# Image-token block with gated linear attention, routed low-rank projections and softmax attention

A Trainium2 kernel in raw Bass, and a series of changes to it. Each change is traced through the code, then its result is given.

Five engine programs run side by side and are ordered only by counted semaphores. The first half gathers image patches at three scales, normalises them and runs gated linear attention in two chunks of 128 tokens, with `qm`, `Vp` and `A` held in `arena`. The second half reuses `arena` as `stack`, which holds fp16 high and low parts of queries and keys, plus a row 64 that carries the negated maxima and ones. Softmax attention then runs over 48 pairs of image and head: `key_scores` fills a PSUM bank, `probs` writes a slot of `pT`, and `weighted_values` accumulates into banks 3 to 5. The remaining matmuls of this stage form the list `WORK`, laid out by `plan()` over `START` and the steps of `USES`, and alternate between banks 6 and 7.

## The inputs

The reference program's inputs, by name, type and shape:

~~~text
x: float32 [4, 3, 64, 64]
cls_tok: float32 [1, 1, 192]
L0_tok_W0: float32 [64, 48]
L0_tok_b0: float32 [64]
L0_tok_W1: float32 [64, 192]
L0_tok_b1: float32 [64]
L0_tok_W2: float32 [64, 768]
L0_tok_b2: float32 [64]
L0_tok_Wf: float32 [192, 192]
L0_tok_bf: float32 [192]
L0_tok_idx0: int32 [4096]
L0_tok_idx1: int32 [1024]
L0_tok_idx2: int32 [256]
L0_attn_Wq: float32 [192, 96]
L0_attn_Wk: float32 [192, 96]
L0_attn_Wv: float32 [192, 192]
L0_attn_Wgk1: float32 [192, 16]
L0_attn_Wgk2: float32 [16, 96]
L0_attn_bgk2: float32 [96]
L0_attn_Wg: float32 [192, 192]
L0_attn_o_norm_w: float32 [16]
L0_attn_Wo: float32 [192, 192]
L0_ffn_W_qkv: float32 [576, 192]
L0_ffn_b_qkv: float32 [576]
L0_ffn_W_gate: float32 [8, 192]
L0_ffn_b_gate: float32 [8]
L0_ffn_A: float32 [8, 16, 192]
L0_ffn_B_lora: float32 [8, 576, 16]
L0_ffn_W_proj: float32 [192, 192]
L0_ffn_b_proj: float32 [192]
~~~

## The kernel

This version passes the check below. Parts that the changes do not touch are left out, as marked.

~~~python
from contextlib import ExitStack
import numpy as np
import concourse.bass as bass
from concourse import mybir
F32 = mybir.dt.float32
F16 = mybir.dt.float16
I32 = mybir.dt.int32
U32 = mybir.dt.uint32
ALU = mybir.AluOpType
ACT = mybir.ActivationFunctionType
AX = mybir.AxisListType
B, IMG, CH = 4, 64, 3
D, H = 192, 12
HALF = D // 2
HK, HV = D // 2 // H, D // H
HD = D // H
E = 64
GP = 16
NTOK = IMG * IMG // GP
TS = 128
NC = NTOK // TS
T = NTOK + 1
NT1, NT2 = NTOK // 4, NTOK // 16
NEXP, RANK = 8, 16
NR = NEXP * RANK
CW = B * TS
BANK = 512
EPS = 1e-5
GATE_NORM = 16.0
Q_SCALE = float(HK) ** -0.5
ATT_SCALE = float(HD) ** -0.5
LORA_SCALE = 32.0 / RANK
HH = H // 2
PACKS = {
# ... lines 35 to 44 left out
ROWS = {"p128": 128, "p96": 96, "p65": 65}
def offsets(pack):
    at, n = {}, 0
    for name, cols in PACKS[pack]:
        at[name] = (n, cols)
        n += cols
    return at, n
PAIRS = B * H
LAG = 2
BANKS = H // 4
STEPS = PAIRS + 5
START = []
USES = [[] for _ in range(STEPS)]
RAWS = [[] for _ in range(STEPS)]
DIVIDES = [[] for _ in range(STEPS)]
def plan():
    for i in range(B):
        qk = [(i, ("qk", m)) for m in range(4)]
        maxima = [(i, ("max", c, hd)) for hd in range(H) for c in range(NC)]
        last = [(i, ("mT",)), (i, ("ck",)), (i, ("cs",))]
        first = H * (i - 1)
        if i == 0:
            START.extend(qk + [(0, ("vc",)), (0, ("v",)), (0, ("cq",))] + [(1, ("qk", m)) for m in range(4)] + [(1, ("cq",))]
                         + maxima + last)
        else:
            if i > 1:
                for k, use in enumerate(qk):
                    USES[first - 3 + k // 2].append(use)
                USES[first - 1].append((i, ("cq",)))
            for k, use in enumerate(maxima):
                USES[first + 1 + k // 3].append(use)
            USES[first + 3].append((i, ("v",)))
            for k, use in enumerate(last):
                USES[first + 9 + k].append(use)
        for b in range(BANKS):
            done = H * i + 4 * b + 4 + LAG
            late = i == B - 1 and b == BANKS - 1
            RAWS[done].append((i, b))
            USES[done + (0 if late else 1)].insert(0, (i, ("den", b)))
            DIVIDES[done + (1 if late else 2)].append((i, b))
        USES[H * i + H + LAG + (1 if i == B - 1 else 3)].insert(0, (i, ("proj",)))
    USES[STEPS - 1].append((B - 1, ("pc",)))
plan()
WORK = START + [use for uses in USES for use in uses]
def work_index(i, key):
    return WORK.index((i, key))
def work_bank(i, key):
    return 6 + work_index(i, key) % 2
def freed(n):
    return sum(key[0] != "den" for _, key in WORK[:n + 1])
def dens(n):
    return sum(key[0] == "den" for _, key in WORK[:n + 1])
def build(nc, pix0, pix1, pix2, index, ones, p128, p96, p65, out):
    n_cols = {p: offsets(p)[1] for p in PACKS}
    with ExitStack() as ctx:
        def sb(name, shape, dt=F32):
            return ctx.enter_context(nc.sbuf_tensor(name, shape, dt))
        packed = {p: sb(p + "_sb", [ROWS[p], n_cols[p]]) for p in PACKS}
        def w(pack, name, rows=None):
            a, n = offsets(pack)[0][name]
            return packed[pack][0:rows or ROWS[pack], a:a + n]
# ... lines 106 to 153 left out
        M = sb("M", [HALF, 12, D])
# ... lines 155 to 177 left out
        def early(shape):
            n = int(np.prod(shape[1:]))
            t = shared[0:shape[0], place[0]:place[0] + n]
            place[0] += n
            return t
        late_place = [0]
        def late(shape, dt=F32):
            n = int(np.prod(shape[1:]))
            words = n if dt == F32 else n // 2
            t = shared[0:shape[0], late_place[0]:late_place[0] + words]
            late_place[0] += words
            return t if dt == F32 else t.bitcast(dt)
# ... lines 190 to 194 left out
        Eq = early([HALF, CW])
        Ek = early([HALF, CW])
        decay = sb("decay", [HALF, NC, 3, B])
        qt = early([HALF, NC * CW]).rearrange("p (c n) -> p c n", c=NC)
        kt = early([HALF, NC * CW]).rearrange("p (c n) -> p c n", c=NC)
        arena = sb("arena", [128, B * 2 * H * T // 2])
        qm = arena[0:HALF, 0:H * CW].rearrange("p (h c) -> p h c", h=H)
        Vp = arena[:, H * CW:H * CW + NC * B * H * 32].rearrange("p (c b h e) -> p c b h e", c=NC, b=B, h=H)
        A = arena[:, H * CW + NC * B * H * 32:H * CW + NC * B * H * 32 + 16 * TS].rearrange("p (n h t) -> p n h t", n=4, h=4)
        stack = arena[:, :].bitcast(F16).rearrange("p (b s h t) -> p b s h t", b=B, s=2, h=H)
        Sc = sb("Sc", [HALF, NC, B, D])
        S1 = sb("S1", [HALF, B, D])
        ktok = sb("ktok", [128, B, HALF])
        NORMW = 2 * CW + 2 * 4
        def norm_buf():
            t = early([HALF, NORMW])
            return [t[:, 0:2 * CW].rearrange("p (i n) -> p i n", i=2)] * NC + [t[:, 2 * CW:NORMW].rearrange("p (i n) -> p i n", i=2)]
        g_log, g_abs, g_raw, g_w, o_sq, o_ln, yT = (norm_buf() for _ in range(7))
        GW = NEXP + NR
# ... lines 214 to 222 left out
        qk_lo = late([HALF, 2, 4, T], F16).rearrange("p (a m t) -> p a m t", a=2, m=4)
        cls_qk = sb("cls_qk", [HALF, 2, 2, 2, H], F16)
        x_rep = sb("x_rep", [HALF, 2, H])
        w_rep = sb("w_rep", [NR, H])
        v2 = late([128, 2, 2, H, 32]).rearrange("p (a c h e) -> p a c h e", a=2, c=2, h=H)
        v_cls = late([HALF, H * 32]).rearrange("p (h e) -> p h e", h=H)
        mx = sb("mx", [128, 2, 2, H])
        mx_cls = sb("mx_cls", [H, 2])
        neg_m = T1t[0:H].rearrange("p a b n -> p (a b n)")[:, 0:T].bitcast(F16).rearrange("p (a t) -> p a t", a=2)
        pT = late([128, 4, 2, T]).rearrange("p (n c t) -> p n c t", n=4, c=2)
        p_cls = late([HALF, 2, T]).rearrange("p (a t) -> p a t", a=2)
        s_clsk = late([H, T])
        s_clsq = late([128, 2 * H * NC]).rearrange("p (a h c) -> p a h c", a=2, h=H)
        p_clsq = late([128, 2 * H * NC]).rearrange("p (a h c) -> p a h c", a=2, h=H)
        raw = late([128, BANKS, T]).rearrange("p (a t) -> p a t", a=BANKS)
        den_r = late([128, 2, T]).rearrange("p (a t) -> p a t", a=2)
        oT = late([128, 2, BANKS, T]).rearrange("p (b a t) -> p b a t", b=2, a=BANKS)
        oT_cls = late([128, BANKS * B]).rearrange("p (a b) -> p a b", a=BANKS)
        res = late([128, NC, B, D]).rearrange("p (c b n) -> p c b n", c=NC, b=B)
        res_cls = G2[0:B, 0, :]
        fin = h
        fin_cls = G2[0:B, 1, :]
        PS = ctx.enter_context(nc.psum_tensor("PS", [128, 8, BANK], F32))
        bounce = nc.dram_tensor("bounce", (B, 2, 4 * HALF, T), F16, kind="Internal").ap()
        NAMES = (
            "weights_a weights_b weights_c idx_loaded gathered_coarse gathered0 gathered1 dve_chain act_chain "
            "cls_cols pads_zero perm_done moments_done rstd_done xh_done cls_T xT_cls_evac bias_done bias_evac M_done "
            "M_evac Wgk_done Wgk_evac cls_proj cls_qk_evac S0_done o_cls g_read g_log g_logsig o_square "
            "ms_done o_log weight_log weight y_done wo_done h1_done coarse_T T2_evac T1_evac Z_done Z1_evac Z2_evac "
            "T0_done T0_evac h_mm h_evac xh_T xT_evac_a xT_evac_v z_done z_read z_log Gc_done decays "
            "q_done k_done qt_done kt_done qm_done v_done v_evac Sin_done sc_done A_done av_done kT_done kT_evac "
            "kv_done S1_done g_done xT2_evac ga_done logits_sub logits_exp disp_done aw_done aw_T wT_evac "
            "reps_done work_full work_free qk_hi_done bounced_out bounced stacked cls_qk_done sT_done p_done "
            "pv_done raw_done den_log den_rec p_cls_in p_cls_done s_clsq_in p_clsq_done p_col_done neg_m_done neg_m_stacked "
            "ones_stacked rows_zero oT_done res_done fin_done stored"
        ).split()
        s = {n: ctx.enter_context(nc.semaphore(n)) for n in NAMES}
        block = ctx.enter_context(nc.Block())
        SC_BANKS = (0, 3, 6, 7)
        NG = B * (H // 4)
        o_ps = PS[0:HALF, 1:3, :]
        NORM = {
            2: (PS[0:HALF, 2, 0:8].rearrange("p (i n) -> p i n", i=2), PS[0:HALF, 4, 0:8].rearrange("p (i n) -> p i n", i=2),
                PS[0:HALF, 3, 0:8].rearrange("p (i n) -> p i n", i=2)),
# ... lines 267 to 269 left out
        TURN = {2: 1, 0: 2, 1: 3}
        def padded(t):
            return bass.AP(t.tensor, t.offset, [list(t.ap[0]), [64, H // 2], [48, 2], [1, HV]])
        def heads(t):
            return t.rearrange("p (a e v) -> p a e v", a=H // 2, e=2)
        def bc(t, shape):
            return t.to_broadcast(shape)
        @block.sync
        def _(sp):
            n128, n96, n65 = (offsets(p)[0] for p in ("p128", "p96", "p65"))
            sp.dma_start(idx[:, :], index).then_inc(s["idx_loaded"], 16)
            a = n128["interp1"][0]
            sp.dma_start(packed["p128"][:, 0:a], p128[:, 0:a]).then_inc(s["weights_a"], 16)
            b = n65["interp2"][0]
            sp.dma_start(packed["p65"][:, 0:b], p65[:, 0:b]).then_inc(s["weights_a"], 16)
            c = n96["W_ga"][0]
            sp.dma_start(packed["p96"][:, 0:c], p96[:, 0:c]).then_inc(s["weights_b"], 16)
            sp.dma_start(packed["p128"][:, a:], p128[:, a:]).then_inc(s["weights_b"], 16)
            sp.dma_start(packed["p65"][:, b:], p65[:, b:]).then_inc(s["weights_c"], 16)
            sp.dma_start(packed["p96"][:, c:], p96[:, c:]).then_inc(s["weights_c"], 16)
            def store(i):
                sp.wait_ge(s["fin_done"], i + 1)
                sp.dma_start(out[i, 1:T, :].rearrange("(c t) n -> t c n", c=NC), fin[:, :, i, :]).then_inc(s["stored"], 16)
            def negated_maxima(i):
                sp.wait_ge(s["neg_m_done"], i + 1)
                sp.dma_start(stack[64:65, i, 0], neg_m[:, i % 2, :]).then_inc(s["neg_m_stacked"], 16)
            for i in range(B):
                for part, t in ((0, qk_hi), (1, qk_lo)):
                    if part == 0:
                        sp.wait_ge(s["qk_hi_done"], 4 * (i + 1))
                    else:
                        sp.wait_ge(s["bounced_out"], i + 1)
                    sp.dma_start(bounce[i, part].rearrange("(m p) c -> p m c", m=4), t[:, i % 2]).then_inc(s["bounced"], 16)
                if i >= 2:
                    negated_maxima(i - 1)
                sp.wait_ge(s["bounced"], 32 * (i + 1))
                for side, parts in ((0, (0, 0, 1, 1)), (1, (0, 1, 0, 1))):
                    for slot, part in enumerate(parts):
                        src = bounce[i, part, side * D:(side + 1) * D, :].rearrange("(h d) c -> d h c", d=HD)
                        sp.dma_start(stack[HD * slot:HD * (slot + 1), i, side], src).then_inc(s["stacked"], 16)
                if i == 0:
                    sp.wait_ge(s["rows_zero"], 1)
                    sp.dma_start(stack[64:65, :, 1], ones).then_inc(s["ones_stacked"], 16)
                elif i == 1:
                    negated_maxima(0)
            negated_maxima(B - 1)
            for i in range(B - 1):
                store(i)
            store(B - 1)
            sp.wait_ge(s["fin_done"], B + 1)
            sp.dma_start(out[:, 0, :], fin_cls).then_inc(s["stored"], 16)
            sp.wait_ge(s["stored"], 16 * (B + 1))
        @block.gpsimd
        def _(pool):
            pool.wait_ge(s["idx_loaded"], 16)
            def gather(dst, table, col, sem):
                pool.indirect_dma_start(dst, None, table, bass.IndirectOffsetOnAxis(ap=idx[:, col:col + 1].bitcast(U32), axis=0)
                                        ).then_inc(s[sem], 16)
            for k in range(2):
                gather(G2[:, k, :], pix2, k, "gathered_coarse")
            for k in range(8):
                gather(G1[:, k, :], pix1, 2 + k, "gathered_coarse")
            for c in range(NC):
                for j in range(GP):
                    gather(G0[:, c, j, :], pix0, 10 + c * GP + j, f"gathered{c}")
            pool.wait_ge(s["av_done"], 2 * NG)
            pool.wait_ge(s["S1_done"], B)
            pool.memset(arena[64:128, :], 0.0).then_inc(s["rows_zero"], 1)
            pool.wait_ge(s["rows_zero"], 1)
            pool.wait_ge(s["weights_b"], 32)
            pool.wait_ge(s["h1_done"], 1 + 2 * NC)
            pool.tensor_tensor(res_cls, h1_cls[:, :], b_proj[0:B, :], ALU.add).then_inc(s["res_done"], 1)
            for c in range(NC):
                for i in range(B):
                    pool.tensor_tensor(res[:, c, i, :], h1[:, c, i, :], b_proj, ALU.add).then_inc(s["res_done"], 1)
            for n in range(PAIRS):
                i, hd = n // H, n % H
                if hd == 0:
                    pool.wait_ge(s["p_clsq_done"], i + 1)
                if n >= 4:
                    pool.wait_ge(s["pv_done"], n - 3)
                pool.tensor_copy(pT[:, n % 4, :, 0], p_clsq[:, i % 2, hd, :]).then_inc(s["p_col_done"], 1)
        @block.scalar
        def _(act):
            chain = [0]
            def link(ins):
                chain[0] += 1
                ins.then_inc(s["act_chain"], 1)
                act.wait_ge(s["act_chain"], chain[0])
            def layer_norm(k, rows, n):
                act.wait_ge(s["moments_done"], k + 1)
                link(act.activation(ln_var[0:rows, k, 0:n], moments[0:rows, k, 0:n, 1], ACT.Ln,
                                    bias=eps[0:rows], scale=1.0))
                act.activation(rstd[0:rows, k, 0:n], ln_var[0:rows, k, 0:n], ACT.Exp, scale=-0.5
                               ).then_inc(s["rstd_done"], 1)
            def gate_parts(j):
                _, g_psum, _ = NORM[j]
                if j == 1:
                    act.wait_ge(s["y_done"], 2)
                act.activation(g_raw[j], g_psum, ACT.Copy).then_inc(s["g_read"], 1)
                act.wait_ge(s["g_read"], TURN[j])
                link(act.activation(g_abs[j], g_raw[j], ACT.Abs))
                link(act.activation(g_abs[j], g_abs[j], ACT.Exp, scale=-1.0))
                act.activation(g_abs[j], g_abs[j], ACT.Ln, bias=1.0).then_inc(s["g_log"], 1)
            def norm(j):
                o_psum, _, ms_psum = NORM[j]
                t = TURN[j]
                act.activation(o_sq[j], o_psum, ACT.Square).then_inc(s["o_square"], 1)
                act.wait_ge(s["ms_done"], t)
                act.activation(o_ln[j], ms_psum, ACT.Ln, bias=eps[0:HALF], scale=1.0).then_inc(s["o_log"], 1)
                act.wait_ge(s["weight_log"], t)
                act.activation(o_sq[j], g_w[j], ACT.Exp).then_inc(s["weight"], 1)
            def route(k, rows, n, slot_g):
                act.wait_ge(s["logits_sub"], k + 1)
                act.activation(pr[0:rows, slot_g, 0, 0:n, :], pr[0:rows, slot_g, 0, 0:n, :], ACT.Exp).then_inc(s["logits_exp"], 1)
            act.preload_act_table_set("natural_log_exp_and_others")
            act.wait_ge(s["weights_a"], 32)
# ... lines 387 to 402 left out
            def tokens(c):
                act.wait_ge(s["T0_done"], c + 1)
                act.activation(T0t[:, c], PS[0:HALF, 4, 0:2 * TS].rearrange("p (a n) -> p a n", a=2), ACT.Copy).then_inc(s["T0_evac"], 1)
                layer_norm(2 + c, 128, B)
                act.wait_ge(s["xh_T"], c + 1)
                if c:
                    act.wait_ge(s["v_done"], 2 * c)
                    act.wait_ge(s["k_done"], c)
                    act.wait_ge(s["g_done"], c)
                act.activation(xT[:, 0, :], PS[0:HALF, 7, :], ACT.Copy).then_inc(s["xT_evac_a"], 1)
            def decays(c):
                act.wait_ge(s["z_done"], c + 1)
                act.activation(zm[:, :], PS[0:HALF, 3, :], ACT.Identity, bias=b_gk, scale=1.0).then_inc(s["z_read"], 1)
                act.wait_ge(s["z_read"], c + 1)
                link(act.activation(za[:, :], zm[:, :], ACT.Abs))
# ... lines 418 to 420 left out
                if c:
                    act.wait_ge(s["qt_done"], c)
                    act.wait_ge(s["kt_done"], c)
                act.activation(Eq[:, :], Gc[:, :], ACT.Exp, scale=1.0 / GATE_NORM).then_inc(s["decays"], 1)
                act.activation(Ek[:, :], Gc[:, :], ACT.Exp, scale=-1.0 / GATE_NORM).then_inc(s["decays"], 1)
                by_image = Gs[:, :].rearrange("p (b t) -> p b t", b=B)
                about = Gc[:, :].rearrange("p (b t) -> p b t", b=B)
                act.activation(decay[:, c, 0, :], by_image[:, :, TS // 2 - 1], ACT.Exp, scale=1.0 / GATE_NORM)
                act.activation(decay[:, c, 1, :], about[:, :, TS - 1], ACT.Exp, scale=1.0 / GATE_NORM)
                act.activation(decay[:, c, 2, :], by_image[:, :, TS - 1], ACT.Exp, scale=1.0 / GATE_NORM).then_inc(s["decays"], 1)
            def values(c):
                for i in range(B):
                    act.wait_ge(s["v_done"], 2 * c + i // 2 + 1)
                    if c == 0 and i == 0:
                        act.wait_ge(s["pads_zero"], 1)
                    v = PS[:, 6 + i // 2, (i % 2) * D:(i % 2 + 1) * D]
                    act.activation(padded(Vp[:, c, i]), heads(v), ACT.Copy).then_inc(s["v_evac"], 1)
            def project(c):
                decays(c)
                act.wait_ge(s["g_done"], c + 1)
                gate_parts(c)
                values(c)
# ... lines 443 to 446 left out
            tokens(1)
            act.wait_ge(s["av_done"], NG)
            norm(0)
            project(1)
            act.wait_ge(s["av_done"], 2 * NG)
            def chunk_in(c):
                if c == 0:
# ... lines 454 to 469 left out
            def high_part(i, m):
                    act.wait_ge(s["work_full"], work_index(i, ("qk", m)) + 1)
                    if i >= 2 and m == 0:
                        act.wait_ge(s["bounced"], 32 * (i - 1))
                    act.activation(qk_hi[:, i % 2, m, :], PS[0:HALF, work_bank(i, ("qk", m)), 0:T], ACT.Identity,
                                   bias=b_qk[:, m:m + 1], scale=1.0).then_inc(s["qk_hi_done"], 1)
            def cls_probs(i):
                act.wait_ge(s["p_cls_in"], i + 1)
                act.wait_ge(s["pads_zero"], 2)
                if i >= 2:
                    act.wait_ge(s["pv_done"], H * (i - 1))
                act.activation(p_cls[0:H, i % 2, :], s_clsk[:, :], ACT.Exp, scale=ATT_SCALE).then_inc(s["p_cls_done"], 1)
            def cls_query_probs(i):
                act.wait_ge(s["s_clsq_in"], i + 1)
                if i >= 2:
                    act.wait_ge(s["p_col_done"], H * (i - 1))
                act.activation(p_clsq[:, i % 2], s_clsq[:, i % 2], ACT.Exp, scale=ATT_SCALE).then_inc(s["p_clsq_done"], 1)
            def probs(n):
                act.wait_ge(s["sT_done"], n + 1)
                if n >= 4:
                    act.wait_ge(s["pv_done"], n - 3)
                act.activation(pT[:, n % 4, :, 1:T], PS[:, n % 3, :].rearrange("p (c t) -> p c t", c=NC), ACT.Exp, scale=ATT_SCALE
                               ).then_inc(s["p_done"], 1)
            def denominators(i, b):
                r = BANKS * i + b
                act.wait_ge(s["work_full"], work_index(i, ("den", b)) + 1)
                if r >= 2:
                    act.wait_ge(s["oT_done"], r - 1)
                act.activation(den_r[:, r % 2, :], PS[:, work_bank(i, ("den", b)), 0:T], ACT.Ln).then_inc(s["den_log"], 1)
                act.wait_ge(s["den_log"], r + 1)
                act.activation(den_r[:, r % 2, :], den_r[:, r % 2, :], ACT.Exp, scale=-1.0).then_inc(s["den_rec"], 1)
            def reads(uses):
                for i, key in uses:
                    if key[0] == "qk":
                        high_part(i, key[1])
                    elif key == ("ck",):
                        cls_probs(i)
                    elif key == ("cs",):
                        cls_query_probs(i)
                    elif key[0] == "den":
                        denominators(i, key[1])
# ... lines 511 to 516 left out
        def _(dve):
            chain = [0]
            def link(ins):
                chain[0] += 1
                ins.then_inc(s["dve_chain"], 1)
                dve.wait_ge(s["dve_chain"], chain[0])
            def copy_then(out_, in_, sem):
                dve.tensor_copy(out_, in_).then_inc(s[sem], 1)
            def layer_norm(k, rows, tiles):
# ... lines 526 to 533 left out
                for i, t in enumerate(tiles):
                    last = dve.tensor_scalar(xh[k][0:rows, i, :], t, moments[0:rows, k, i, 0:1], rstd[0:rows, k, i:i + 1],
                                             ALU.subtract, ALU.mult)
                last.then_inc(s["xh_done"], 1)
            def gate_logsig(j):
                dve.wait_ge(s["g_log"], TURN[j])
                if j == 1:
                    dve.wait_ge(s["weight_log"], 2)
                dve.scalar_tensor_tensor(g_log[j], g_raw[j], 0.0, g_abs[j], ALU.min, ALU.subtract).then_inc(s["g_logsig"], 1)
            def norm(j):
                o_psum, _, _ = NORM[j]
                t = TURN[j]
                dve.wait_ge(s["o_log"], t)
                dve.wait_ge(s["g_logsig"], t)
                dve.scalar_tensor_tensor(g_w[j], o_ln[j], -0.5, g_log[j], ALU.mult, ALU.add).then_inc(s["weight_log"], 1)
                dve.wait_ge(s["weight"], t)
                link(dve.scalar_tensor_tensor(g_w[j], g_raw[j], o_norm, o_sq[j], ALU.mult, ALU.mult))
                dve.tensor_tensor(yT[j], o_psum, g_w[j], ALU.mult).then_inc(s["y_done"], 1)
# ... lines 552 to 588 left out
                def wide(x):
                    return x.unsqueeze(2).to_broadcast([rows, n, NEXP])
# ... lines 591 to 620 left out
            def routed_psum(slot_g):
                if slot_g == 2:
                    return [PS[0:B, 3, 0:GW]]
                return [PS[:, 6 + i // 2, (i % 2) * GW:(i % 2 + 1) * GW] for i in range(B)]
# ... lines 625 to 654 left out
            def project(c):
# ... lines 656 to 672 left out
                if c:
                    dve.wait_ge(s["sc_done"], NG * c)
                for hd in range(H):
                    dve.tensor_scalar(qm[:, hd, :], qt[:, c, :], headcol[:, hd:hd + 1], None, ALU.mult).then_inc(s["qm_done"], 1)
                dve.wait_ge(s["decays"], 3 * c + 3)
                for i in range(B):
# ... lines 679 to 681 left out
            def scores(c):
                for g in range(NG):
                    n = NG * c + g
                    dve.wait_ge(s["sc_done"], n + 1)
                    if n >= 4:
                        dve.wait_ge(s["av_done"], n - 3)
                    sc = PS[:, SC_BANKS[n % 4], :].rearrange("p (h t) -> p h t", h=4)
                    dve.tensor_tensor(A[:, n % 4], sc, causal.unsqueeze(1).to_broadcast([128, 4, TS]), ALU.mult
                                      ).then_inc(s["A_done"], 1)
            def h1_sum(c):
                for a, bank in ((0, 0), (1, 3)):
                    dve.wait_ge(s["wo_done"], 1 + 2 * c + a + 1)
                    dve.tensor_tensor(h1[:, c, 2 * a:2 * a + 2, :], PS[:, bank, 0:2 * D].rearrange("p (a n) -> p a n", a=2),
                                      h[:, c, 2 * a:2 * a + 2, :], ALU.add).then_inc(s["h1_done"], 1)
# ... lines 696 to 699 left out
            for i in range(B):
# ... lines 701 to 704 left out
                dve.scalar_tensor_tensor(S1[:, i, :], S0[:, :], decay[:, 0, 2, i:i + 1], S1[:, i, :], ALU.mult, ALU.add
                                         ).then_inc(s["S1_done"], 1)
            dve.wait_ge(s["S1_done"], B)
            tokens(1)
            norm(0)
# ... lines 710 to 715 left out
            def chunk_in(c):
                dve.wait_ge(s["h1_done"], 1 + 2 * (c + 1))
                layer_norm(4 + c, 128, [h1[:, c, i, :] for i in range(B)])
                dve.wait_ge(s["xh_T"], 2 + c + 1)
                dve.tensor_copy(xT2[:, 1, :, 1 + c * TS:1 + (c + 1) * TS], PS[0:HALF, 5, :].rearrange("p (b n) -> p b n", b=B)
                                ).then_inc(s["xT2_evac"], 1)
                route(128, routed_psum(c), c)
# ... lines 723 to 726 left out
            dve.memset(p_cls, 0.0)
            dve.memset(v_cls, 0.0).then_inc(s["pads_zero"], 1)
            dve.wait_ge(s["pads_zero"], 2)
            dve.memset(v2[:, :, :, :, 0], 1.0)
            dve.tensor_copy(v_cls[0:H, :, 0], ident[0:H, 0:H]).then_inc(s["pads_zero"], 1)
            dve.wait_ge(s["pads_zero"], 3)
            def read(n):
# ... lines 734 to 759 left out
                    def by_head(t):
                        return t.rearrange("p (h v) -> p h v", h=H)
                    link(dve.tensor_tensor(v, by_head(ps[0:H, 0:D]), by_head(b_v[0:H, :]), ALU.add))
                    dve.tensor_tensor(v, v, by_head(to_heads), ALU.mult).then_inc(s["work_free"], 1)
                elif kind == "v":
                    if i >= 2:
                        dve.wait_ge(s["pv_done"], H * (i - 1))
                    for c in range(NC):
                        last = dve.tensor_tensor(v2[:, i % 2, c, :, 1:1 + HD], ps[:, c * D:(c + 1) * D].rearrange("p (h v) -> p h v", h=H),
                                                 b_v.rearrange("p (h v) -> p h v", h=H), ALU.add)
                    last.then_inc(s["work_free"], 1)
                elif kind == "cq":
                    dve.tensor_reduce(mx_cls[:, i % 2:i % 2 + 1], ps[0:H, 0:T], AX.X, ALU.max).then_inc(s["work_free"], 1)
                elif kind == "max":
                    c, hd = key[1:]
                    dve.tensor_reduce(mx[:, i % 2, c, hd:hd + 1], ps[:, 0:T], AX.X, ALU.max).then_inc(s["work_free"], 1)
                elif kind == "mT":
                    if i >= 2:
                        dve.wait_ge(s["neg_m_stacked"], 16 * (i - 1))
                    dve.tensor_scalar(neg_m[:, i % 2, 0:1], mx_cls[:, i % 2:i % 2 + 1], -1.0, None, ALU.mult)
                    dve.tensor_scalar(neg_m[:, i % 2, 1:T], ps[0:H, 0:NTOK], -1.0, None, ALU.mult).then_inc(s["work_free"], 1)
                    dve.wait_ge(s["work_free"], freed(n))
                    dve.nop().then_inc(s["neg_m_done"], 1)
                elif kind == "ck":
                    if i >= 1:
                        dve.wait_ge(s["p_cls_done"], i)
                    dve.tensor_tensor(s_clsk[:, :], ps[0:H, 0:T], neg_m[:, i % 2, :], ALU.add).then_inc(s["work_free"], 1)
                    dve.wait_ge(s["work_free"], freed(n))
                    dve.nop().then_inc(s["p_cls_in"], 1)
                elif kind == "cs":
                    if i >= 2:
                        dve.wait_ge(s["p_clsq_done"], i - 1)
                    dve.tensor_copy(s_clsq[:, i % 2], ps[:, 0:H * NC].rearrange("p (h c) -> p h c", h=H)).then_inc(s["work_free"], 1)
                    dve.wait_ge(s["work_free"], freed(n))
                    dve.nop().then_inc(s["s_clsq_in"], 1)
# ... lines 795 to 802 left out
            def take_raw(i, b):
                dve.wait_ge(s["pv_done"], H * i + 4 * b + 4)
                if i:
                    dve.wait_ge(s["oT_done"], BANKS * (i - 1) + b + 1)
                    dve.wait_ge(s["work_full"], work_index(i - 1, ("den", b)) + 1)
                dve.tensor_copy(raw[:, b, :], PS[:, 3 + b, 0:T]).then_inc(s["raw_done"], 1)
            def divide(i, b):
                r = BANKS * i + b
                dve.wait_ge(s["raw_done"], r + 1)
                dve.wait_ge(s["den_rec"], r + 1)
                if i >= 2 and b == 0:
                    dve.wait_ge(s["work_full"], work_index(i - 2, ("proj",)) + 1)
                dve.tensor_tensor(oT_cls[:, b, i:i + 1], raw[:, b, 0:1], den_r[:, r % 2, 0:1], ALU.mult)
                dve.tensor_tensor(oT[:, i % 2, b, :], raw[:, b, :], den_r[:, r % 2, :], ALU.mult).then_inc(s["oT_done"], 1)
            n_use = 0
            for _ in START:
# ... lines 819 to 829 left out
        def _(pe):
            def halves(out_, lhs, rhs):
                for half in range(2):
                    last = pe.matmul(out_, lhs[half], rhs[half], start=(half == 0), stop=(half == 1), skip_group_check=True)
                return last
            def turn(bank_ap, x, half, sem=None):
                rows = x.partition_size() if hasattr(x, "partition_size") else None
                return pe.transpose(bank_ap, x, ident)
# ... lines 838 to 842 left out
            for i, (f, level) in enumerate(factors):
                last = pe.matmul(PS[0:HALF, 2 + i // 2, (i % 2) * D:(i % 2 + 1) * D], f, Wf[level][0:E], start=True, stop=True)
                if i % 2:
                    last.then_inc(s["M_done"], 1)
            pe.wait_ge(s["xh_done"], 1)
            for half in range(2):
                last = pe.transpose(PS[0:HALF, 0, half * 128:(half + 1) * 128], xh[0][:, 0, half * HALF:(half + 1) * HALF], ident)
# ... lines 850 to 868 left out
            def mean_squares(j):
                _, _, ms_psum = NORM[j]
                pe.wait_ge(s["o_square"], TURN[j])
                for m in range(2):
                    last = pe.matmul(ms_psum[:, m, :], head_mean, o_sq[j][:, m, :], start=True, stop=True)
                last.then_inc(s["ms_done"], 1)
# ... lines 875 to 877 left out
            halves(PS[0:B, 0, 0:D], [yT[2][:, i, :] for i in range(2)], [Wo[:, i, :] for i in range(2)]).then_inc(s["wo_done"], 1)
            pe.wait_ge(s["xh_done"], 2)
            for half in range(2):
                last = pe.transpose(PS[0:HALF, 2, half * B:(half + 1) * B], xh[1][0:B, 0, half * HALF:(half + 1) * HALF],
# ... lines 882 to 904 left out
            def tokens(c):
# ... lines 906 to 917 left out
                else:
                    pe.wait_ge(s["A_done"], NG)
                for i in range(B):
                    out_ = PS[:, 5 + i // 2, (i % 2) * D:(i % 2 + 1) * D]
# ... lines 922 to 924 left out
                    if i % 2:
                        last.then_inc(s["h_mm"], 1)
                pe.wait_ge(s["xh_done"], 2 + c + 1)
                if c:
                    pe.wait_ge(s["S1_done"], B)
                for half in range(2):
                    for i in range(B):
# ... lines 932 to 954 left out
            def queries_keys(c):
                x = [xT[:, i, :] for i in range(2)]
                if c:
                    pe.wait_ge(s["y_done"], 2)
                halves(PS[0:HALF, 1, :], [Wq[:, i, :] for i in range(2)], x).then_inc(s["q_done"], 1)
                halves(PS[0:HALF, 2, :], [Wk[:, i, :] for i in range(2)], x).then_inc(s["k_done"], 1)
            def linear_attention(c):
# ... lines 962 to 974 left out
                def scores(n):
                    g = n - NG * c
                    i, hg = g // 3, g % 3
                    pe.wait_ge(s["qm_done"], H * c + 4 * hg + 4)
                    if g >= 4:
                        pe.wait_ge(s["A_done"], n - 3)
                    pe.matmul(PS[:, SC_BANKS[n % 4], :], kt[:, c, i * TS:(i + 1) * TS],
                              qm[:, 4 * hg:4 * hg + 4, i * TS:(i + 1) * TS], start=True, stop=True).then_inc(s["sc_done"], 1)
                def values(n):
                    g = n - NG * c
                    i, hg = g // 3, g % 3
                    pe.wait_ge(s["A_done"], n + 1)
                    for a in (0, 2, 1, 3):
                        hd = 4 * hg + a
                        pair = hd // 2
                        row = 32 * (pair % 3)
                        last = pe.matmul(PS[row:row + 32, 1 + pair // 3, i * TS:(i + 1) * TS], Vp[:, c, i, hd, :], A[:, n % 4, a, :],
                                         start=False, stop=False, skip_group_check=True)
                    last.then_inc(s["av_done"], 1)
                for g in range(NG + 2):
                    if g < NG:
# ... lines 996 to 998 left out
            def out_projection(c):
                pe.wait_ge(s["y_done"], 1 + c + 1)
                for i in range(B):
                    last = halves(PS[:, (0, 3)[i // 2], (i % 2) * D:(i % 2 + 1) * D],
                                  [yT[c][:, a, i * TS:(i + 1) * TS] for a in range(2)], [Wo[:, a, :] for a in range(2)])
                    if i % 2:
                        last.then_inc(s["wo_done"], 1)
            tokens(0)
            project(0)
            linear_attention(0)
            pe.wait_ge(s["A_done"], NG)
            for i in range(B):
                last = pe.transpose(PS[:, 0, i * HALF:(i + 1) * HALF], kt[:, 0, i * TS:(i + 1) * TS], ident96)
# ... lines 1012 to 1026 left out
            linear_attention(1)
            pe.wait_ge(s["A_done"], 2 * NG)
            mean_squares(1)
            out_projection(1)
            def chunk_in(c):
                pe.wait_ge(s["xh_done"], 4 + c + 1)
                if c == 0:
                    pe.wait_ge(s["g_read"], 3)
# ... lines 1035 to 1069 left out
            def work(i, key):
# ... lines 1071 to 1102 left out
                    steps = [(a, b, half) for a, b in ((0, 0), (0, 1), (1, 0)) for half in range(2)]
                    for n_, (a, b, half) in enumerate(steps):
                        t = (qk_hi, qk_lo)[b]
                        last = pe.matmul(ps[0:H, 0:T], cls_qk[:, side, a, half, :], t[:, i % 2, 2 * (1 - side) + half, :],
                                         start=(n_ == 0), stop=(n_ == len(steps) - 1))
                elif kind == "max":
                    c, hd = key[1:]
                    if c == 0 and hd == 0:
                        pe.wait_ge(s["stacked"], 128 * (i + 1))
                        pe.wait_ge(s["rows_zero"], 1)
                        pe.wait_ge(s["ones_stacked"], 16)
                    last = pe.matmul(ps[:, 0:T], stack[:, i, 0, hd, 1 + c * TS:1 + (c + 1) * TS], stack[:, i, 1, hd, :],
                                     start=True, stop=True)
                elif kind == "mT":
                    pe.wait_ge(s["work_free"], freed(work_index(i, ("max", NC - 1, H - 1))))
                    for c in range(NC):
                        last = pe.transpose(ps[0:H, c * TS:(c + 1) * TS], mx[:, i % 2, c, :], ident)
                elif kind == "cs":
                    pe.wait_ge(s["neg_m_stacked"], 16 * (i + 1))
                    pe.wait_ge(s["ones_stacked"], 16)
                    for hd in range(H):
                        for c in range(NC):
                            last = pe.matmul(ps[:, NC * hd + c:NC * hd + c + 1], stack[:, i, 1, hd, 1 + c * TS:1 + (c + 1) * TS],
                                             stack[:, i, 0, hd, 0:1], start=True, stop=True)
                elif kind == "den":
                    pe.wait_ge(s["raw_done"], BANKS * i + key[1] + 1)
                    last = pe.matmul(ps[:, 0:T], den_rows, raw[:, key[1], :], start=True, stop=True)
                elif kind == "proj":
                    for b in range(BANKS):
                        pe.wait_ge(s["oT_done"], BANKS * i + b + 1)
                        for c in range(NC):
                            last = pe.matmul(ps[:, c * D:(c + 1) * D], oT[:, i % 2, b, 1 + c * TS:1 + (c + 1) * TS], W_proj[:, b, :],
                                             start=(b == 0 and c == 0), stop=(b == BANKS - 1), skip_group_check=True)
                elif kind == "pc":
                    for b in range(BANKS):
                        last = pe.matmul(ps[0:B, 0:D], oT_cls[:, b, :], W_proj[:, b, :], start=(b == 0), stop=(b == BANKS - 1))
                last.then_inc(s["work_full"], 1)
            def key_scores(n):
                i, hd = n // H, n % H
                if n >= 3:
                    pe.wait_ge(s["p_done"], n - 2)
                for c in range(NC):
                    last = pe.matmul(PS[:, n % 3, c * NTOK:(c + 1) * NTOK], stack[:, i, 1, hd, 1 + c * TS:1 + (c + 1) * TS],
                                     stack[:, i, 0, hd, 1:T], start=True, stop=True)
                last.then_inc(s["sT_done"], 1)
            def weighted_values(n):
                i, hd = n // H, n % H
                bank = 3 + hd // 4
                if hd % 4 == 0:
                    if i:
                        pe.wait_ge(s["raw_done"], BANKS * (i - 1) + hd // 4 + 1)
                    pe.wait_ge(s["p_cls_done"], i + 1)
                    pe.matmul(PS[:, bank, 0:T], v_cls[:, hd:hd + 4, :], p_cls[:, i % 2, :], start=True, stop=False,
                              skip_group_check=True)
                pe.wait_ge(s["p_done"], n + 1)
                pe.wait_ge(s["p_col_done"], n + 1)
                row = 32 * (hd % 4)
                for c in range(NC):
                    last = pe.matmul(PS[row:row + 32, bank, 0:T], v2[:, i % 2, c, hd, :], pT[:, n % 4, c, :],
                                     start=False, stop=False, skip_group_check=True)
                last.then_inc(s["pv_done"], 1)
            for j, key in START:
                work(j, key)
            for g in range(STEPS):
                if g < PAIRS:
                    key_scores(g)
                for j, key in USES[g]:
                    work(j, key)
                if 0 <= g - LAG < PAIRS:
                    weighted_values(g - LAG)
def interpolation(length, n_out):
    pos = (np.arange(n_out, dtype=np.float32) + np.float32(0.5)) * np.float32(length / n_out) - np.float32(0.5)
    pos = np.clip(pos, np.float32(0), np.float32(length - 1))
    lo = np.floor(pos).astype(np.int32)
    up = np.minimum(lo + 1, length - 1)
    frac = (pos - lo).astype(np.float32)
    m = np.zeros((length, n_out), np.float32)
    np.add.at(m, (lo, np.arange(n_out)), np.float32(1) - frac)
    np.add.at(m, (up, np.arange(n_out)), frac)
    return m
def kernel(**inputs):
# ... lines 1184 to 1188 left out
    def patches(p):
        n = IMG // p
        return np.ascontiguousarray(x.reshape(B, CH, n, p, n, p).transpose(2, 4, 0, 3, 5, 1).reshape(n * n, B * p * p * CH))
# ... lines 1192 to 1195 left out
    def split(m):
        return m.reshape(2, HALF, -1).transpose(1, 0, 2).reshape(HALF, -1)
    def rows(v, n):
        return np.broadcast_to(v.reshape(1, -1), (n, v.size))
# ... lines 1200 to 1224 left out
    parts = {
# ... lines 1226 to 1231 left out
        "b_gk": a["attn_bgk2"].reshape(HALF, 1), "o_norm": np.tile(a["attn_o_norm_w"], HH).reshape(HALF, 1),
# ... lines 1233 to 1256 left out
    args = [nc.dram_tensor("in_" + n, v.shape, mybir.dt.from_np(v.dtype), kind="ExternalInput").ap() for n, v in arrays.items()]
    out = nc.dram_tensor("out_0", (B, T, D), F32, kind="ExternalOutput").ap()
# ... lines 1259 to 1262 left out
~~~

## The check

Each version is built for the chip and then run in the instruction-level simulator with its race detector on. The run must end, and the outputs must be finite and agree with the reference within bounds. A version can fail by a data race (a PSUM bank conflict among them), a semaphore race, a deadlock, NaN or inf, wrong values, a read of memory that it has not written, or a refusal by the build. The simulator fills memory that was never written with NaN and refuses most reads of bytes that still belong to an earlier tile.

## Change 1, to the kernel above

~~~diff
--- before.py
+++ after.py
@@ -51,6 +51,7 @@
     return at, n
 PAIRS = B * H
 LAG = 2
+SLOTS = 8
 BANKS = H // 4
 STEPS = PAIRS + 5
 START = []
@@ -201,7 +202,7 @@
         qm = arena[0:HALF, 0:H * CW].rearrange("p (h c) -> p h c", h=H)
         Vp = arena[:, H * CW:H * CW + NC * B * H * 32].rearrange("p (c b h e) -> p c b h e", c=NC, b=B, h=H)
         A = arena[:, H * CW + NC * B * H * 32:H * CW + NC * B * H * 32 + 16 * TS].rearrange("p (n h t) -> p n h t", n=4, h=4)
-        stack = arena[:, :].bitcast(F16).rearrange("p (b s h t) -> p b s h t", b=B, s=2, h=H)
+        stack = arena[0:65, :].bitcast(F16).rearrange("p (b s h t) -> p b s h t", b=B, s=2, h=H)
         Sc = sb("Sc", [HALF, NC, B, D])
         S1 = sb("S1", [HALF, B, D])
         ktok = sb("ktok", [128, B, HALF])
@@ -254,7 +255,7 @@
             "kv_done S1_done g_done xT2_evac ga_done logits_sub logits_exp disp_done aw_done aw_T wT_evac "
             "reps_done work_full work_free qk_hi_done bounced_out bounced stacked cls_qk_done sT_done p_done "
             "pv_done raw_done den_log den_rec p_cls_in p_cls_done s_clsq_in p_clsq_done p_col_done neg_m_done neg_m_stacked "
-            "ones_stacked rows_zero oT_done res_done fin_done stored"
+            "ones_stacked oT_done res_done fin_done stored"
         ).split()
         s = {n: ctx.enter_context(nc.semaphore(n)) for n in NAMES}
         block = ctx.enter_context(nc.Block())
@@ -300,18 +301,15 @@
                     else:
                         sp.wait_ge(s["bounced_out"], i + 1)
                     sp.dma_start(bounce[i, part].rearrange("(m p) c -> p m c", m=4), t[:, i % 2]).then_inc(s["bounced"], 16)
-                if i >= 2:
-                    negated_maxima(i - 1)
                 sp.wait_ge(s["bounced"], 32 * (i + 1))
                 for side, parts in ((0, (0, 0, 1, 1)), (1, (0, 1, 0, 1))):
                     for slot, part in enumerate(parts):
                         src = bounce[i, part, side * D:(side + 1) * D, :].rearrange("(h d) c -> d h c", d=HD)
                         sp.dma_start(stack[HD * slot:HD * (slot + 1), i, side], src).then_inc(s["stacked"], 16)
                 if i == 0:
-                    sp.wait_ge(s["rows_zero"], 1)
                     sp.dma_start(stack[64:65, :, 1], ones).then_inc(s["ones_stacked"], 16)
-                elif i == 1:
-                    negated_maxima(0)
+                else:
+                    negated_maxima(i - 1)
             negated_maxima(B - 1)
             for i in range(B - 1):
                 store(i)
@@ -332,10 +330,6 @@
             for c in range(NC):
                 for j in range(GP):
                     gather(G0[:, c, j, :], pix0, 10 + c * GP + j, f"gathered{c}")
-            pool.wait_ge(s["av_done"], 2 * NG)
-            pool.wait_ge(s["S1_done"], B)
-            pool.memset(arena[64:128, :], 0.0).then_inc(s["rows_zero"], 1)
-            pool.wait_ge(s["rows_zero"], 1)
             pool.wait_ge(s["weights_b"], 32)
             pool.wait_ge(s["h1_done"], 1 + 2 * NC)
             pool.tensor_tensor(res_cls, h1_cls[:, :], b_proj[0:B, :], ALU.add).then_inc(s["res_done"], 1)
@@ -1109,9 +1103,7 @@
                     c, hd = key[1:]
                     if c == 0 and hd == 0:
                         pe.wait_ge(s["stacked"], 128 * (i + 1))
-                        pe.wait_ge(s["rows_zero"], 1)
-                        pe.wait_ge(s["ones_stacked"], 16)
-                    last = pe.matmul(ps[:, 0:T], stack[:, i, 0, hd, 1 + c * TS:1 + (c + 1) * TS], stack[:, i, 1, hd, :],
+                    last = pe.matmul(ps[:, 0:T], stack[0:64, i, 0, hd, 1 + c * TS:1 + (c + 1) * TS], stack[0:64, i, 1, hd, :],
                                      start=True, stop=True)
                 elif kind == "mT":
                     pe.wait_ge(s["work_free"], freed(work_index(i, ("max", NC - 1, H - 1))))
@@ -1122,8 +1114,8 @@
                     pe.wait_ge(s["ones_stacked"], 16)
                     for hd in range(H):
                         for c in range(NC):
-                            last = pe.matmul(ps[:, NC * hd + c:NC * hd + c + 1], stack[:, i, 1, hd, 1 + c * TS:1 + (c + 1) * TS],
-                                             stack[:, i, 0, hd, 0:1], start=True, stop=True)
+                            last = pe.matmul(ps[:, NC * hd + c:NC * hd + c + 1], stack[0:65, i, 1, hd, 1 + c * TS:1 + (c + 1) * TS],
+                                             stack[0:65, i, 0, hd, 0:1], start=True, stop=True)
                 elif kind == "den":
                     pe.wait_ge(s["raw_done"], BANKS * i + key[1] + 1)
                     last = pe.matmul(ps[:, 0:T], den_rows, raw[:, key[1], :], start=True, stop=True)
@@ -1142,8 +1134,8 @@
                 if n >= 3:
                     pe.wait_ge(s["p_done"], n - 2)
                 for c in range(NC):
-                    last = pe.matmul(PS[:, n % 3, c * NTOK:(c + 1) * NTOK], stack[:, i, 1, hd, 1 + c * TS:1 + (c + 1) * TS],
-                                     stack[:, i, 0, hd, 1:T], start=True, stop=True)
+                    last = pe.matmul(PS[:, n % 3, c * NTOK:(c + 1) * NTOK], stack[0:65, i, 1, hd, 1 + c * TS:1 + (c + 1) * TS],
+                                     stack[0:65, i, 0, hd, 1:T], start=True, stop=True)
                 last.then_inc(s["sT_done"], 1)
             def weighted_values(n):
                 i, hd = n // H, n % H
~~~

The change narrows `stack` to 65 partitions, drops the `arena[64:128, :]` memset and `rows_zero`, gives each matmul only the rows it needs, and issues `negated_maxima(i - 1)` after image i's `stacked` transfers. Two things are to be checked: whether every write into `stack` row 64 follows the last linear-attention read of `arena`, and whether `neg_m_stacked` can always reach the count that `cs` awaits.

Row 64 has two writers, both on the sync queue: the `ones` transfer at i = 0, behind `bounced` at 32, and later `negated_maxima`. The first bounce needs `qk_hi_done` at 4, and `high_part`, which raises it, is defined behind `act.wait_ge(s["av_done"], 2 * NG)`, count 24. That increment sits on the last `values` matmul. Matmuls complete in program order (the Trainium skill, "TensorE: Matmul & The Clock Gate"), so the reads of `qm`, `Vp` and `A` are over. Rows 65 to 127 need no zeros: `max` reads 0:64, `cs` and `key_scores` read 0:65. Row 64 is filled in time: `cs` awaits `neg_m_stacked` and `ones_stacked`, and the tensor queue issues it ahead of its image's `key_scores`. The pool's next writes still wait for `h1_done` at 5, which `h1_sum(1)` raises after `out_projection(1)`, behind `linear_attention(1)` on the tensor queue.

`cs` of image i - 1 awaits `neg_m_stacked` at 16 * i, and that transfer follows image i's bounces, which need its four `qk` uses. `START` holds image 1's `qk` ahead of `cs` of image 0. Images 2 and 3 have `qk` in `USES[9]`, `USES[10]` and `USES[21]`, `USES[22]`, ahead of `cs` in `USES[11]` and `USES[23]`. In front of the call for i >= 2 come, newly, the `bounced` wait, fed by the two bounces just issued, and eight transfers without a wait of their own. Image 3's call follows the loop. Every count is reached.

Verdict: it passes the check.

Result: the version passed the check.

## Change 2, on top of change 1

~~~diff
--- before.py
+++ after.py
@@ -51,7 +51,6 @@
     return at, n
 PAIRS = B * H
 LAG = 2
-SLOTS = 8
 BANKS = H // 4
 STEPS = PAIRS + 5
 START = []
@@ -239,7 +238,7 @@
         den_r = late([128, 2, T]).rearrange("p (a t) -> p a t", a=2)
         oT = late([128, 2, BANKS, T]).rearrange("p (b a t) -> p b a t", b=2, a=BANKS)
         oT_cls = late([128, BANKS * B]).rearrange("p (a b) -> p a b", a=BANKS)
-        res = late([128, NC, B, D]).rearrange("p (c b n) -> p c b n", c=NC, b=B)
+        res = h1
         res_cls = G2[0:B, 0, :]
         fin = h
         fin_cls = G2[0:B, 1, :]
@@ -255,7 +254,7 @@
             "kv_done S1_done g_done xT2_evac ga_done logits_sub logits_exp disp_done aw_done aw_T wT_evac "
             "reps_done work_full work_free qk_hi_done bounced_out bounced stacked cls_qk_done sT_done p_done "
             "pv_done raw_done den_log den_rec p_cls_in p_cls_done s_clsq_in p_clsq_done p_col_done neg_m_done neg_m_stacked "
-            "ones_stacked oT_done res_done fin_done stored"
+            "ones_stacked rows_zero oT_done res_done fin_done stored"
         ).split()
         s = {n: ctx.enter_context(nc.semaphore(n)) for n in NAMES}
         block = ctx.enter_context(nc.Block())
~~~

The change makes `res` a second name for `h1` instead of a separate `late` buffer, removes the constant `SLOTS`, and declares the semaphore `rows_zero` again. Two things are to be checked: whether every `layer_norm` read of `h1` in the vector engine's `chunk_in` is ordered before the pool's in-place additions of `b_proj`, and whether no engine waits on `rows_zero`, which nothing increments.

`chunk_in(0)` waits for `h1_done` at 3 and hands `h1[:, 0, i, :]` to `layer_norm`; `chunk_in(1)` waits for 5 and hands over `h1[:, 1, i, :]`. With `res = h1` the pool writes those same bytes, beginning with `res[:, 0, 0, :]`. In the version it starts from, two waits stand between the gathers and the additions: `weights_b` at 32 and `h1_done` at 1 + 2 * NC = 5.

The fifth increment sits on the second addition of `h1_sum(1)`. It says that `h1` has been written, and it covers no vector instruction behind that addition. `layer_norm` reports the end of its reads through `xh_done`, which the pool does not await. Nothing keeps the pool from adding `b_proj` into `h1[:, 0, 0, :]` while the statistics of `chunk_in(0)` are being taken from it, so a write meets an unordered read.

`rows_zero` is declared, but the waits on it in the sync, pool and tensor blocks were already gone, so no engine blocks on it. `SLOTS` had no user. The race on `h1` decides.

Verdict: it fails with a data race.

Result: the version failed with a data race.

~~~text
RaceCondition: Single-core race (core 0)
WRITE(h1) without proper synchronization with prior op READ(h1) which is DVE instruction #175, but this WRITE is only synchronized with DVE instructions through #174.
Prior Instruction I-1119 : DVE BNStats wait:S[h1_done]>=3 out=[dt.float32@stats_set+96:[[144, 128], [1, 6]]] in=[dt.float32@h1_set:[[1536, 128], [1, 192]]] 
Current Instruction I-263 :  PL TensorTensor out=[dt.float32@h1_set:[[1536, 128], [1, 192]]] in=[dt.float32@h1_set:[[1536, 128], [1, 192]], dt.float32@p128_sb_set+977:[[2641, 128], [1, 192]]] op=AluOpType.add  update:S[res_done]++1
~~~

## Change 3, to the kernel above

~~~diff
--- before.py
+++ after.py
@@ -51,6 +51,7 @@
     return at, n
 PAIRS = B * H
 LAG = 2
+SLOTS = 8
 BANKS = H // 4
 STEPS = PAIRS + 5
 START = []
@@ -229,7 +230,7 @@
         mx = sb("mx", [128, 2, 2, H])
         mx_cls = sb("mx_cls", [H, 2])
         neg_m = T1t[0:H].rearrange("p a b n -> p (a b n)")[:, 0:T].bitcast(F16).rearrange("p (a t) -> p a t", a=2)
-        pT = late([128, 4, 2, T]).rearrange("p (n c t) -> p n c t", n=4, c=2)
+        pT = late([128, SLOTS, 2, T]).rearrange("p (n c t) -> p n c t", n=SLOTS, c=2)
         p_cls = late([HALF, 2, T]).rearrange("p (a t) -> p a t", a=2)
         s_clsk = late([H, T])
         s_clsq = late([128, 2 * H * NC]).rearrange("p (a h c) -> p a h c", a=2, h=H)
@@ -238,7 +239,7 @@
         den_r = late([128, 2, T]).rearrange("p (a t) -> p a t", a=2)
         oT = late([128, 2, BANKS, T]).rearrange("p (b a t) -> p b a t", b=2, a=BANKS)
         oT_cls = late([128, BANKS * B]).rearrange("p (a b) -> p a b", a=BANKS)
-        res = late([128, NC, B, D]).rearrange("p (c b n) -> p c b n", c=NC, b=B)
+        res = h1
         res_cls = G2[0:B, 0, :]
         fin = h
         fin_cls = G2[0:B, 1, :]
@@ -300,8 +301,6 @@
                     else:
                         sp.wait_ge(s["bounced_out"], i + 1)
                     sp.dma_start(bounce[i, part].rearrange("(m p) c -> p m c", m=4), t[:, i % 2]).then_inc(s["bounced"], 16)
-                if i >= 2:
-                    negated_maxima(i - 1)
                 sp.wait_ge(s["bounced"], 32 * (i + 1))
                 for side, parts in ((0, (0, 0, 1, 1)), (1, (0, 1, 0, 1))):
                     for slot, part in enumerate(parts):
@@ -310,8 +309,8 @@
                 if i == 0:
                     sp.wait_ge(s["rows_zero"], 1)
                     sp.dma_start(stack[64:65, :, 1], ones).then_inc(s["ones_stacked"], 16)
-                elif i == 1:
-                    negated_maxima(0)
+                else:
+                    negated_maxima(i - 1)
             negated_maxima(B - 1)
             for i in range(B - 1):
                 store(i)
@@ -338,6 +337,7 @@
             pool.wait_ge(s["rows_zero"], 1)
             pool.wait_ge(s["weights_b"], 32)
             pool.wait_ge(s["h1_done"], 1 + 2 * NC)
+            pool.wait_ge(s["xh_done"], 4 + NC)
             pool.tensor_tensor(res_cls, h1_cls[:, :], b_proj[0:B, :], ALU.add).then_inc(s["res_done"], 1)
             for c in range(NC):
                 for i in range(B):
@@ -346,9 +346,9 @@
                 i, hd = n // H, n % H
                 if hd == 0:
                     pool.wait_ge(s["p_clsq_done"], i + 1)
-                if n >= 4:
-                    pool.wait_ge(s["pv_done"], n - 3)
-                pool.tensor_copy(pT[:, n % 4, :, 0], p_clsq[:, i % 2, hd, :]).then_inc(s["p_col_done"], 1)
+                if n >= SLOTS:
+                    pool.wait_ge(s["pv_done"], n - SLOTS + 1)
+                pool.tensor_copy(pT[:, n % SLOTS, :, 0], p_clsq[:, i % 2, hd, :]).then_inc(s["p_col_done"], 1)
         @block.scalar
         def _(act):
             chain = [0]
@@ -486,9 +486,9 @@
                 act.activation(p_clsq[:, i % 2], s_clsq[:, i % 2], ACT.Exp, scale=ATT_SCALE).then_inc(s["p_clsq_done"], 1)
             def probs(n):
                 act.wait_ge(s["sT_done"], n + 1)
-                if n >= 4:
-                    act.wait_ge(s["pv_done"], n - 3)
-                act.activation(pT[:, n % 4, :, 1:T], PS[:, n % 3, :].rearrange("p (c t) -> p c t", c=NC), ACT.Exp, scale=ATT_SCALE
+                if n >= SLOTS:
+                    act.wait_ge(s["pv_done"], n - SLOTS + 1)
+                act.activation(pT[:, n % SLOTS, :, 1:T], PS[:, n % 3, :].rearrange("p (c t) -> p c t", c=NC), ACT.Exp, scale=ATT_SCALE
                                ).then_inc(s["p_done"], 1)
             def denominators(i, b):
                 r = BANKS * i + b
@@ -1145,22 +1145,23 @@
                     last = pe.matmul(PS[:, n % 3, c * NTOK:(c + 1) * NTOK], stack[:, i, 1, hd, 1 + c * TS:1 + (c + 1) * TS],
                                      stack[:, i, 0, hd, 1:T], start=True, stop=True)
                 last.then_inc(s["sT_done"], 1)
-            def weighted_values(n):
-                i, hd = n // H, n % H
-                bank = 3 + hd // 4
-                if hd % 4 == 0:
-                    if i:
-                        pe.wait_ge(s["raw_done"], BANKS * (i - 1) + hd // 4 + 1)
-                    pe.wait_ge(s["p_cls_done"], i + 1)
-                    pe.matmul(PS[:, bank, 0:T], v_cls[:, hd:hd + 4, :], p_cls[:, i % 2, :], start=True, stop=False,
-                              skip_group_check=True)
-                pe.wait_ge(s["p_done"], n + 1)
-                pe.wait_ge(s["p_col_done"], n + 1)
-                row = 32 * (hd % 4)
+            def weighted_values(i, b):
+                first = H * i + 4 * b
+                if i:
+                    pe.wait_ge(s["raw_done"], BANKS * (i - 1) + b + 1)
+                pe.wait_ge(s["p_cls_done"], i + 1)
+                pe.matmul(PS[:, 3 + b, 0:T], v_cls[:, 4 * b:4 * b + 4, :], p_cls[:, i % 2, :], start=True, stop=False,
+                          skip_group_check=True)
                 for c in range(NC):
-                    last = pe.matmul(PS[row:row + 32, bank, 0:T], v2[:, i % 2, c, hd, :], pT[:, n % 4, c, :],
-                                     start=False, stop=False, skip_group_check=True)
-                last.then_inc(s["pv_done"], 1)
+                    for a in range(4):
+                        n = first + a
+                        if c == 0:
+                            pe.wait_ge(s["p_done"], n + 1)
+                            pe.wait_ge(s["p_col_done"], n + 1)
+                        last = pe.matmul(PS[32 * a:32 * a + 32, 3 + b, 0:T], v2[:, i % 2, c, 4 * b + a, :], pT[:, n % SLOTS, c, :],
+                                         start=False, stop=False, skip_group_check=True)
+                        if c == NC - 1:
+                            last.then_inc(s["pv_done"], 1)
             for j, key in START:
                 work(j, key)
             for g in range(STEPS):
@@ -1168,8 +1169,8 @@
                     key_scores(g)
                 for j, key in USES[g]:
                     work(j, key)
-                if 0 <= g - LAG < PAIRS:
-                    weighted_values(g - LAG)
+                if 0 <= g - LAG < PAIRS and (g - LAG) % 4 == 3:
+                    weighted_values((g - LAG) // H, (g - LAG) % H // 4)
 def interpolation(length, n_out):
     pos = (np.arange(n_out, dtype=np.float32) + np.float32(0.5)) * np.float32(length / n_out) - np.float32(0.5)
     pos = np.clip(pos, np.float32(0), np.float32(length - 1))
~~~

The change gives `pT` eight slots, runs `weighted_values` once per four heads, makes `res` alias `h1` behind an `xh_done` wait, and moves `negated_maxima`. Two things are to be checked: whether the `pv_done`, `p_done` and `p_col_done` waits protect each `pT` slot without forming a cycle, and whether `xh_done` at `4 + NC` covers every read of `h1` before the pool's in-place additions.

Slot n % 8 of `pT` is written by `probs(n)` and the pool's column copy; from n = 8 both wait for `pv_done` at n - 7. That semaphore rises once per head, in head order, on the head's last matmul, so n - 7 means heads 0 to n - 8 are read. The reader waits for `p_done` and `p_col_done` at n + 1 in its c = 0 pass. When `key_scores(g)` awaits `probs(g - 3)`, which needs `pv_done` at g - 10, at least g - 5 heads are already issued. The group at `first` needs `probs(first + 3)`, thus first - 4, with `first` heads issued. No circle forms.

`layer_norm` raises `xh_done` once per call. The tensor queue awaits 1, 2, then 3 and 4 in `tokens`, 5 and 6 in `chunk_in`. So 4 + NC = 6 belongs to the last `tensor_scalar` of `chunk_in(1)`, and on the in-order vector queue both chunks' reads of `h1` come before it.

For `negated_maxima`, `qk` of images 2 and 3 (`USES[9]`, `USES[10]`; `USES[21]`, `USES[22]`) precedes the dependent `cs` in `USES[11]` and `USES[23]`.

Verdict: it passes the check.

Result: the version passed the check.

## Change 4, on top of change 3

~~~diff
--- before.py
+++ after.py
@@ -65,20 +65,20 @@
         last = [(i, ("mT",)), (i, ("ck",)), (i, ("cs",))]
         first = H * (i - 1)
         if i == 0:
-            START.extend(qk + [(0, ("vc",)), (0, ("v",)), (0, ("cq",))] + [(1, ("qk", m)) for m in range(4)] + [(1, ("cq",))]
-                         + maxima + last)
+            START.extend(qk + [(0, ("vc",)), (0, ("v",)), (0, ("cq",)), (1, ("qk", 0)), (1, ("qk", 1))] + maxima[0:8]
+                         + [(1, ("qk", 2))] + maxima[8:12] + [(1, ("qk", 3))] + maxima[12:16] + [(1, ("cq",))] + maxima[16:] + last)
         else:
             if i > 1:
-                for k, use in enumerate(qk):
-                    USES[first - 3 + k // 2].append(use)
-                USES[first - 1].append((i, ("cq",)))
+                for k, use in enumerate(qk + [(i, ("cq",))]):
+                    USES[first - 9 + k // 2].append(use)
+            begin, steps = (first, 9) if i == 1 else (first - 2, 10)
             for k, use in enumerate(maxima):
-                USES[first + 1 + k // 3].append(use)
+                USES[begin + k * steps // len(maxima)].append(use)
             USES[first + 3].append((i, ("v",)))
             for k, use in enumerate(last):
-                USES[first + 9 + k].append(use)
+                USES[begin + steps + (0, 1, 2 if i == 1 else 3)[k]].append(use)
         for b in range(BANKS):
-            done = H * i + 4 * b + 4 + LAG
+            done = H * i + 4 * b + 3 + LAG + 1
             late = i == B - 1 and b == BANKS - 1
             RAWS[done].append((i, b))
             USES[done + (0 if late else 1)].insert(0, (i, ("den", b)))
@@ -1109,9 +1109,7 @@
                     c, hd = key[1:]
                     if c == 0 and hd == 0:
                         pe.wait_ge(s["stacked"], 128 * (i + 1))
-                        pe.wait_ge(s["rows_zero"], 1)
-                        pe.wait_ge(s["ones_stacked"], 16)
-                    last = pe.matmul(ps[:, 0:T], stack[:, i, 0, hd, 1 + c * TS:1 + (c + 1) * TS], stack[:, i, 1, hd, :],
+                    last = pe.matmul(ps[:, 0:T], stack[0:64, i, 0, hd, 1 + c * TS:1 + (c + 1) * TS], stack[0:64, i, 1, hd, :],
                                      start=True, stop=True)
                 elif kind == "mT":
                     pe.wait_ge(s["work_free"], freed(work_index(i, ("max", NC - 1, H - 1))))
@@ -1122,8 +1120,8 @@
                     pe.wait_ge(s["ones_stacked"], 16)
                     for hd in range(H):
                         for c in range(NC):
-                            last = pe.matmul(ps[:, NC * hd + c:NC * hd + c + 1], stack[:, i, 1, hd, 1 + c * TS:1 + (c + 1) * TS],
-                                             stack[:, i, 0, hd, 0:1], start=True, stop=True)
+                            last = pe.matmul(ps[:, NC * hd + c:NC * hd + c + 1], stack[0:65, i, 1, hd, 1 + c * TS:1 + (c + 1) * TS],
+                                             stack[0:65, i, 0, hd, 0:1], start=True, stop=True)
                 elif kind == "den":
                     pe.wait_ge(s["raw_done"], BANKS * i + key[1] + 1)
                     last = pe.matmul(ps[:, 0:T], den_rows, raw[:, key[1], :], start=True, stop=True)
~~~

The change reorders the work in `START` and `USES`, limits the `max` matmuls to 64 rows and `cs` to 65, and drops two waits from `max`. Two things are to be checked: whether the tensor engine issues all `qk` work of image i before the `cs` of image i - 1 that awaits `neg_m_stacked`, and whether `key_scores`, still reading all of `stack`, is ordered after `rows_zero`.

`cs` of image i - 1 waits for `neg_m_stacked` at 16 * i, and the sync queue issues that transfer after image i's bounces, which need `qk_hi_done` at 4 * (i + 1). In `START` image 1's last two `qk` uses stand after 8 and 12 maxima, ahead of `last`. Image 2 has `qk` in `USES[3]` and `USES[4]`, against `cs` of image 1 in `USES[11]`; image 3 has 15 and 16 against 23. `max` of images 2 and 3 starts in `USES[10]` and `USES[22]`; its `stacked` counts of 384 and 512 need no later maxima than `mT` of image 0 in `START` and of image 1 in `USES[9]`.

The pool raises `rows_zero` on its memset. The sync queue waits for it before the `ones` transfer, and `cs` waits for `ones_stacked` at 16. `cs` of image 0 ends `START`, which the tensor queue works off before `key_scores(0)`; the other three stand at steps 11, 23 and 35, before heads 12, 24 and 36. So every `key_scores` follows the zeros. `max` reads rows 0:64 only, which the memset does not touch.

Verdict: it passes the check.

Result: the version passed the check.

## Change 5, to the kernel above

~~~diff
--- before.py
+++ after.py
@@ -238,7 +238,7 @@
         den_r = late([128, 2, T]).rearrange("p (a t) -> p a t", a=2)
         oT = late([128, 2, BANKS, T]).rearrange("p (b a t) -> p b a t", b=2, a=BANKS)
         oT_cls = late([128, BANKS * B]).rearrange("p (a b) -> p a b", a=BANKS)
-        res = late([128, NC, B, D]).rearrange("p (c b n) -> p c b n", c=NC, b=B)
+        res = h1
         res_cls = G2[0:B, 0, :]
         fin = h
         fin_cls = G2[0:B, 1, :]
~~~

The change drops the separate `late` buffer for `res` and makes `res` another name for `h1`, so the pool adds `b_proj` in place. Two things are to be checked: whether every use of `res` or `h1` after the additions expects the sum with `b_proj`, and whether the pool's waits order its writes after the `layer_norm` reads of `h1` in `chunk_in`.

`chunk_in(c)` passes `h1[:, c, i, :]` to `layer_norm`, which expects what `h1_sum` stored, without `b_proj`. The pool's `pool.tensor_tensor(res[:, c, i, :], h1[:, c, i, :], b_proj, ALU.add)` left `h1` untouched while `res` was a buffer of its own; now it overwrites its source. The normalisation reads must therefore end before the additions. The class row is apart: `res_cls` lies in `G2` and its source is `h1_cls`.

In front of the additions the pool waits for `av_done` at 24, `S1_done` at 4, `rows_zero` at 1, `weights_b` at 32 and `h1_done` at 5. These count value matmuls, state updates, the memset, weight transfers and additions into `h1`. The fifth `h1_done` sits on the second addition of `h1_sum(1)` and covers no vector instruction behind it.

`chunk_in(0)` begins reading at `h1_done` 3 and `chunk_in(1)` at the same 5 that frees the pool. Both report their end through `xh_done`, which the pool does not await. The first full addition, into `res[:, 0, 0, :]`, is unordered against the statistics that `chunk_in(0)` takes from `h1[:, 0, 0, :]`: a data race.

Verdict: it fails with a data race.

Result: the version failed with a data race.

~~~text
RaceCondition: Single-core race (core 0)
WRITE(h1) without proper synchronization with prior op READ(h1) which is DVE instruction #175, but this WRITE is only synchronized with DVE instructions through #174.
Prior Instruction I-1124 : DVE BNStats wait:S[h1_done]>=3 out=[dt.float32@stats_set+96:[[144, 128], [1, 6]]] in=[dt.float32@h1_set:[[1536, 128], [1, 192]]] 
Current Instruction I-268 :  PL TensorTensor out=[dt.float32@h1_set:[[1536, 128], [1, 192]]] in=[dt.float32@h1_set:[[1536, 128], [1, 192]], dt.float32@p128_sb_set+977:[[2641, 128], [1, 192]]] op=AluOpType.add  update:S[res_done]++1
~~~
